# A change to a kernel

A Trainium2 kernel in raw Bass. Each change is traced through the code before it is run; then its result is given, and at the end why.

## The inputs

The reference program's inputs, by name, type and shape:

~~~text
x: float32 [3125, 16]
src: int32 [103125]
dst: int32 [103125]
edge_attr_16: float32 [103125, 16]
edge_attr_6: float32 [103125, 6]
edge_type_8: int32 [103125]
L0_gnn_W1: float32 [16, 48]
L0_gnn_b1: float32 [48]
L0_gnn_W2: float32 [48, 32]
L0_gnn_b2: float32 [32]
L0_gnn_Wfc: float32 [32, 16]
L0_gnn_bfc: float32 [16]
L1_gnn_kW1: float32 [6, 128]
L1_gnn_kb1: float32 [128]
L1_gnn_kW2: float32 [128, 128]
L1_gnn_kb2: float32 [128]
L1_gnn_kW3: float32 [128, 256]
L1_gnn_kb3: float32 [256]
L1_gnn_root_W: float32 [4, 16, 16]
L1_gnn_root_b: float32 [4, 16]
L2_gnn_W1: float32 [8, 16, 32]
L2_gnn_root1: float32 [16, 32]
L2_gnn_b1: float32 [32]
L2_gnn_W2: float32 [8, 32, 16]
L2_gnn_root2: float32 [32, 16]
L2_gnn_b2: float32 [16]
L3_gnn_W_msg: float32 [16, 256]
L3_gnn_b_msg: float32 [256]
L3_gnn_W_attn: float32 [16, 256]
L3_gnn_b_attn: float32 [256]
~~~

## The kernel

This version passes the check below. Parts that the changes do not touch are left out, as marked.

~~~python
from contextlib import ExitStack
# ... lines 2 to 7 stand in the diff
ACT = mybir.ActivationFunctionType
AX_X = mybir.AxisListType.X
P = 128
N, E, LAT = 3125, 103125, 16
NP, NT = 125, 25
COLS = -(-E // P)
CH = 26
NCH = COLS // CH
HALF = NCH // 2
PAIRS = CH // 2
REL = 8
KD = 128
DEPTH = 4
EPS = 1e-5
BIG = 3.0e38
SKIP = 4096
J3 = 13
N3 = COLS // J3
# ... lines 26 to 31 stand in the diff
    body(1, 1)
    with eng.Fori(1, HALF) as turn:
        body(turn * 2, 0)
        body(turn * 2 + 1, 1)
    body(NCH - 1, 0)
def over_chunks3(eng, body):
    body(0, 0)
    body(1, 1)
    with eng.Fori(1, N3 // 2 - 1) as turn:
        body(turn * 2, 0)
        body(turn * 2 + 1, 1)
    body(N3 - 2, 0)
    body(N3 - 1, 1)
def known(k):
# ... lines 46 to 52 stand in the diff
            return ctx.enter_context(nc.sbuf_tensor(name, shape, dt))
        def sem(name):
            return ctx.enter_context(nc.semaphore(name))
        def dram(name, shape, dt=F32):
            return nc.dram_tensor(name, shape, dt, kind="Internal").ap()
        table16 = dram("table16", [N, 16])
        table32 = dram("table32", [N, 32])
        rel32 = dram("rel32", [N * REL, 32])
        rel16 = dram("rel16", [N * REL, 16])
        sums16 = dram("sums16", [P * COLS, 16])
        sums32 = dram("sums32", [P * COLS, 32])
        dst_rows = dram("dst_rows", [P, COLS])
# ... lines 65 to 70 stand in the diff
        notstart = sb("notstart", [P, COLS])
        weight = sb("weight", [P, COLS])
        spans = sb("spans", [P, N])
        ident = sb("ident", [P, P])
        last_edge = sb("last_edge", [NP, NT], I32)
        has = sb("has", [NP, NT])
# ... lines 77 to 79 left out
        X = sb("X", [NP, NT, 16])
# ... lines 81 to 87 left out
        kW1s = sb("kW1s", [6, KD]); kW2s = sb("kW2s", [KD, KD]); kW3s = sb("kW3s", [KD, CC])
        kb1s = sb("kb1s", [KD, 1]); kb2s = sb("kb2s", [KD, 1])
        kb3s = sb("kb3s", [1, CC]); kb3p = sb("kb3p", [1, 3, CC], BF16); kb3r = sb("kb3r", [1, 2, CC])
        kb3w = sb("kb3w", [3, 2, CC], BF16)
        ones3 = sb("ones3", [3, P], BF16)
        rootWs = sb("rootWs", [16, DEPTH, 16]); rootbs = sb("rootbs", [NP, DEPTH, 16])
        RW1s = sb("RW1s", [16, REL, 32]); Rroot1s = sb("Rroot1s", [16, 32]); Rb1s = sb("Rb1s", [NP, 32])
# ... lines 95 to 111 stand in the diff
                v = v.rearrange("p (a b c) -> p a b c", a=shape[0], b=shape[1])
            return v
        rows = [[carve(P, CH, 32) for _ in range(2)] for _ in range(1)][0]
        scan_in = carve(P, 32, CH + 1)
# ... lines 116 to 130 stand in the diff
        dstf = carve(P, COLS)
        typei = carve(P, COLS, dt=I32)
        typef = carve(P, COLS)
        nextsame = carve(P, COLS)
        relf = [carve(P, COLS) for _ in range(REL)]
        relsum = [carve(P, COLS) for _ in range(REL)]
        back = carve(P, COLS)
        total = carve(P, COLS)
# ... lines 139 to 145 stand in the diff
        hits = carve(NP, COLS); hits_n = carve(P, N + 1)
        small = carve(P, 64)
        firstrow_i = carve(P, P, dt=I32); lastrow_i = carve(P, P, dt=I32)
        firstrow = carve(P, P); lastrow = carve(P, P)
        iota_c = carve(P, P, dt=I32); colno = carve(P, P)
# ... lines 151 to 161 left out
        at[0] = 0
# ... lines 163 to 173 left out
        at[0] = 0
# ... lines 175 to 181 left out
        at[0] = AFTER_PEAK
        node_att = carve(NP, NT, 2 * CC)
        nohas = carve(NP, NT)
        at[0] = 2 * CC * (J3 + 1) * 2
        summed = carve(NP, NT, 16); summed2 = carve(NP, NT, 16)
        colfirst, collast, nextfirst, spanval, partno, ones1, spaneq, spanneg = (small[:, i:i + 1] for i in range(8))
        ps = ctx.enter_context(nc.psum_tensor("ps", [P, 8, 512], F32))
# ... lines 189 to 191 left out
        table_written = sem("table_written")
        index_loaded = [sem(f"index_loaded{s}") for s in range(2)]
        gathered = [sem(f"gathered{s}") for s in range(2)]
        paced = sem("paced")
        rows_taken = sem("rows_taken")
# ... lines 197 to 210 left out
        to_sqrt = sem("to_sqrt"); sqrt_done = sem("sqrt_done")
        to_gelu = sem("to_gelu"); gelu_done = sem("gelu_done")
        ea_loaded = [sem(f"ea_loaded{s}") for s in range(2)]
# ... lines 214 to 219 stand in the diff
        ends_counted = sem("ends_counted")
        pre_pe = sem("pre_pe"); pre_pe2 = sem("pre_pe2"); pre_pool = sem("pre_pool")
# ... lines 222 to 243 left out
        def dense_out(bank, width, t):
            per = 512 // width
            return ps[0:NP, bank + t // per, (t % per) * width:(t % per + 1) * width]
        def dense_all(bank, width):
            per = 512 // width
            for t0 in range(0, NT, per):
                n = min(per, NT - t0)
                yield t0, n, ps[0:NP, bank + t0 // per, 0:n * width].rearrange("p (t c) -> p t c", c=width)
# ... lines 252 to 259 stand in the diff
            (W1s[:, :], W1), (W2s[:, :], W2), (Wfcs[:, :], Wfc),
            (kW1s[:, :], kW1), (kW2s[:, :], kW2), (kW3s[:, :], kW3),
            (kb1s[:, :], kb1.rearrange("(p a) -> p a", a=1)), (kb2s[:, :], kb2.rearrange("(p a) -> p a", a=1)),
            (kb3s[:, :], kb3.rearrange("(a n) -> a n", a=1)),
# ... lines 264 to 276 left out
        def _(sp):
            for to, frm in LOADS:
                sp.dma_start(to, frm).then_inc(loaded, 16)
            sp.wait_ge(nexti_cleared, 1)
            sp.dma_start(nexti[0:P - 1, :], ends[0:1, 1:P].rearrange("a p -> p a")).then_inc(pre_dma, 16)
            sp.wait_ge(kb3_split, 1)
            for i in range(3):
                for j in range(2):
                    sp.dma_start(kb3w[i:i + 1, j, :], kb3p[0:1, i, :]).then_inc(pre_dma, 16)
            sp.wait_ge(dstf_made, 1)
            sp.dma_start(dst_rows, dstf[:, :]).then_inc(pre_dma, 16)
            sp.wait_ge(relidx_made, 1)
            sp.dma_start(rel_index, srci[:, :]).then_inc(pre_dma, 16)
            sp.wait_ge(endidx_made, 1)
# ... lines 291 to 296 stand in the diff
                idx_v = indices[st].rearrange("p (k u) -> p k u", u=CH)
                ea_v = eaT.rearrange("c (k n) -> c k n", k=NCH)
                sp.wait_ge(table_ready, st + 1)
                if kind == "weighted":
                    w = 256 if C == 32 else 128
                    sp.wait_ge(y_taken, NT * (st - 5))
                    sp.dma_start(tables[st].rearrange("(p t r) c -> p (t r c)", t=NT, r=REL),
                                 ysb[:, :, 0:w].rearrange("p t c -> p t c")).then_inc(table_written, 16)
                elif C == 32:
                    sp.dma_start(tables[st].rearrange("(p t) c -> p t c", t=NT), feat[:, :, 0:32]).then_inc(table_written, 16)
# ... lines 307 to 336 stand in the diff
            sp.dma_start(table16.rearrange("(p t) c -> p t c", t=NT), X[:, :, :]).then_inc(table_written, 16)
            for half_, (w, b) in enumerate(((Wa, ba), (Wm, bm))):
# ... lines 339 to 351 left out
            def load3(k, s):
                before = not known(k) or k >= 2
                if before:
                    sp.wait_ge(x_gathered[s], half(k) * (16 * J3))
# ... lines 356 to 367 left out
            sp.dma_start(node_att, attn_table.rearrange("(p t) c -> p t c", t=NT)[:, :, CC:3 * CC]).then_inc(tail_dma, 16)
# ... lines 369 to 372 left out
        def _(pool):
            nc.gpsimd.iota(iota_n, [[1, N + 1]], base=0, channel_multiplier=0).then_inc(pre_pool, 1)
# ... lines 375 to 381 left out
            pool.wait_ge(pre_dma, 16 * 9)
# ... lines 383 to 387 left out
            for st, (name, C, kind) in enumerate(STAGES[:upto]):
                ib = [16 * (HALF + 1) * st, 16 * HALF * st]
                pool.wait_ge(table_written, 16 * (st + 1))
                def body(k, s):
                    pool.wait_ge(index_loaded[s], half(k) * 16 + (ib[s] + 16))
                    if kind == "mlp":
                        if not isinstance(k, int) or k >= 2:
                            pool.wait_ge(prod_done, k * PAIRS + (NCH * PAIRS * (st - 2) - PAIRS))
                    elif not isinstance(k, int) or k >= 2:
                        taken = st if st < 2 else st - DEPTH
                        pool.wait_ge(rows_taken, k + (NCH * taken - 1))
# ... lines 399 to 405 stand in the diff
                            .then_inc(gathered[s], 16)
                over_chunks(pool, body)
                pool.wait_ge(stored[0], 16 * (HALF + 1) * (st + 1))
                pool.wait_ge(stored[1], 16 * HALF * (st + 1))
# ... lines 410 to 413 left out
            pool.wait_ge(table_written, 16 * 9)
# ... lines 415 to 428 left out
            def body3(k, s):
# ... lines 430 to 434 left out
                if not known(k) or k >= 1:
                    pool.wait_ge(end_loaded[1 - s], half(k + 1) * 16)
                    pool.wait_ge(rows_made, k * 3)
                if not known(k) or k + 2 < N3:
                    pool.wait_ge(scored, k * J3 + J3)
                    pool.wait_ge(L3_loaded[s], half(k) * 48 + 96)
# ... lines 441 to 453 left out
            nc.gpsimd.indirect_dma_start(own, None, attn_table, bass.IndirectOffsetOnAxis(fix_index[:, :], 0),
                                         bounds_check=N - 1, oob_is_err=False).then_inc(tail_gather, 16)
            pool.wait_ge(fixed, 1)
            nc.gpsimd.indirect_dma_start(attn_table, bass.IndirectOffsetOnAxis(fix_index[:, :], 0), both, None,
                                         bounds_check=N - 1, oob_is_err=False).then_inc(tail_scatter, 16)
        @block.scalar
        def _(act):
            def dense_copies(d):
                cin = DENSE[d][0]
                for g in range(NG):
# ... lines 464 to 467 left out
                    nc.scalar.activation(featT[0:cin, g * GROUP * NP:g * GROUP * NP + n], ps[0:cin, g % 2, 0:n],
                                         ACT.Copy).then_inc(featT_ready, 1)
            def sqrt(n):
# ... lines 471 to 476 stand in the diff
            sqrt(2)
            for d in range(DEPTH):
# ... lines 479 to 499 stand in the diff
            for n, d in enumerate((7, 8)):
                if upto <= 6 + n:
# ... lines 502 to 504 left out
                for t in range(NT):
                    act.wait_ge(y_ready, NT * n + t + 1)
                    nc.scalar.activation(ysb[:, t, 0:w], ps[0:NP, 2 + t % 2, 0:w], ACT.Copy).then_inc(y_taken, 1)
# ... lines 508 to 511 left out
            def make_neg(k, s):
                act.wait_ge(L3_loaded[s], half(k) * 48 + 48)
# ... lines 514 to 545 left out
        def _(pe):
# ... lines 547 to 554 left out
            nc.tensor.matmul(ps[:, 7, REL:2 * REL], intake2, lastf[:, 1, :], start=True, stop=True).then_inc(pre_pe, 1)
            def dense(d):
# ... lines 557 to 572 left out
                if d in REL_W:
                    n = d - 7
                    W, width = REL_W[d]
                    for t in range(NT):
                        if NT * n + t >= 2:
# ... lines 578 to 583 stand in the diff
                for t in range(NT):
                    m = nc.tensor.matmul(dense_out(span_bank(C), C, t), spans[:, t:t + NT * (NP - 1) + 1:NT], last,
                                         start=True, stop=True)
                m.then_inc(spans_summed, 1)
            for st, (name, C, kind) in enumerate(STAGES[:upto]):
                if kind == "mlp":
# ... lines 590 to 631 stand in the diff
                if st == 0:
                    dense(0)
# ... lines 634 to 639 left out
            def body3(k, s):
                pe.wait_ge(L3_loaded[s], half(k) * 48 + 48)
# ... lines 642 to 665 left out
        def _(dve):
            v = nc.vector
            n_made = [0]
            def step(ins):
                ins.then_inc(made, 1)
                n_made[0] += 1
                dve.wait_ge(made, n_made[0])
# ... lines 673 to 682 left out
            v.tensor_copy(dstf, dsti).then_inc(dstf_made, 1)
            dve.wait_ge(dstf_made, 1)
            step(v.tensor_copy(colfirst, dstf[:, 0:1]))
            step(v.tensor_copy(collast, dstf[:, COLS - 1:COLS]))
            dve.wait_ge(pre_pool, 5)
            step(v.tensor_copy(node_row, iota_n))
# ... lines 689 to 694 stand in the diff
            dve.wait_ge(pre_pe, 1)
            step(v.tensor_copy(rowno_f, ps[0:NP, 6, 0:NT + 1]))
            v.tensor_copy(rowno, rowno_f).then_inc(rowno_made, 1)
# ... lines 698 to 716 left out
            dve.wait_ge(pre_dma, 16 * 9)
# ... lines 718 to 721 left out
            step(v.tensor_scalar(spans[:, :], node_row[:, 0:N], spanneg, None, ALU.is_equal))
            step(v.tensor_copy(endf, nextsame))
            step(v.tensor_copy(endf[:, COLS - 1:COLS], spaneq))
            step(v.scalar_tensor_tensor(out=endf, in0=endf, scalar=float(SKIP), in1=dstf, op0=ALU.mult, op1=ALU.add))
# ... lines 726 to 731 stand in the diff
            step(v.memset(prevlast_row[:, 0:1], 0.0))
            step(v.tensor_tensor(prevlast_row[:, 1:P], lastrow[:, 0:P - 1], firstrow[:, 1:P], ALU.is_equal))
            step(v.tensor_tensor(wholerow, wholerow, prevlast_row, ALU.mult))
            step(v.tensor_scalar(chain[:, :], wholerow, -1.0, BIG, ALU.add, ALU.mult))
            step(v.tensor_scalar(wholerow, node_row[:, 0:P], partno, None, ALU.is_equal))
# ... lines 737 to 764 left out
            for r in range(REL):
                step(v.scalar_tensor_tensor(out=back, in0=isfirst, scalar=inout[:, 0, r:r + 1], in1=relsum[r],
                                            op0=ALU.mult, op1=ALU.add))
                step(v.scalar_tensor_tensor(out=total, in0=islast, scalar=inout[:, 1, r:r + 1], in1=back,
                                            op0=ALU.mult, op1=ALU.add))
                step(v.scalar_tensor_tensor(out=back, in0=total, scalar=-1.0, in1=relf[r], op0=ALU.add, op1=ALU.mult))
# ... lines 771 to 777 stand in the diff
                return b.unsqueeze(1).broadcast_to([NP, n, c])
            n_sqrt = [0]
# ... lines 780 to 807 left out
            def edge_sums(st, C, kind):
                taken = st if st < 2 else st - DEPTH
                sin = scan_in.rearrange("p a b -> p (a b)")[:, 0:C * (CH + 1)]
                sfl = scan_flag.rearrange("p a b -> p (a b)")[:, 0:C * (CH + 1)]
                sout = scan_out.rearrange("p a b -> p (a b)")[:, 0:C * (CH + 1)]
# ... lines 813 to 818 stand in the diff
                    r = rows[s].rearrange("p a b -> p (a b)")[:, 0:CH * C].rearrange("p (u c) -> p u c", c=C)
                    o = scanned_rows[s].rearrange("p a b -> p (a b)")[:, 0:CH * C].rearrange("p (u c) -> p u c", c=C)
                    flags = notstart[:, :].rearrange("p (k u) -> p k u", u=CH)[:, k, :]
                    if not isinstance(k, int) or k0 + k >= 1:
                        dve.wait_ge(scanned, k + k0)
# ... lines 824 to 830 stand in the diff
                                q = k * PAIRS + i
                                dve.wait_ge(w_ready, q + (q0 + 1))
                                if not isinstance(q, int) or q0 + q >= 2:
                                    dve.wait_ge(reduced, q + (q0 - 1))
                                v.tensor_tensor(prod[b].rearrange("p t (i o) -> p t i o", i=16),
                                                ps[:, b, :].rearrange("p (t i o) -> p t i o", t=2, i=16),
                                                r[:, 2 * i:2 * i + 2, :].unsqueeze(3).broadcast_to([P, 2, 16, 16]),
                                                ALU.mult).then_inc(prod_done, 1)
                            if i:
                                q = k * PAIRS + i - 1
                                dve.wait_ge(prod_done, q + (q0 + 1))
                                v.tensor_reduce(sin3[:, :, 2 * i - 1:2 * i + 1].rearrange("p o t -> p t o"),
                                                prod[1 - b].rearrange("p t (i o) -> p t o i", i=16), AX_X, ALU.add)\
# ... lines 844 to 850 stand in the diff
                            v.tensor_tensor(to, r, w.unsqueeze(2).broadcast_to([P, CH, C]), ALU.mult).then_inc(rows_taken, 1)
                        else:
                            v.tensor_copy(to, r).then_inc(rows_taken, 1)
                        dve.wait_ge(rows_taken, k + (NCH * taken + 1))
# ... lines 855 to 860 left out
                    v.tensor_copy(sin3[:, :, 0:1], sout3[:, :, CH:CH + 1]).then_inc(carried, 1)
                    sb0 = 16 * ((HALF + 1) if s == 0 else HALF) * st
# ... lines 863 to 870 stand in the diff
            v.tensor_tensor(f16, X[:, :, :], over_t(dinv[:, :], 16), ALU.mult).then_inc(table_ready, 1)
            edge_sums(0, 16, "plain")
            a = finish_sums(0, 16)
            step(v.tensor_tensor(a, a, f16, ALU.add))
            dve.wait_ge(table_written, 16)
# ... lines 876 to 892 left out
            dve.wait_ge(table_written, 32)
# ... lines 894 to 898 left out
            for d in range(DEPTH):
# ... lines 900 to 910 left out
                dve.wait_ge(table_written, 16 * (st + 1))
# ... lines 912 to 917 left out
            if upto > 6:
# ... lines 919 to 925 left out
                dve.wait_ge(table_written, 16 * 7)
# ... lines 927 to 950 left out
            def score(k, s):
                dve.wait_ge(x_gathered[s], half(k) * (16 * J3) + 16 * J3)
                if not known(k) or k >= 2:
                    dve.wait_ge(rows_made, k * 3 - 3)
                for u in range(J3):
                    dve.wait_ge(wa_ready, k * J3 + (u + 1))
                    to = scores[s].rearrange("p a (i o u) -> p a i o u", i=16, o=16)[:, :, :, :, u + 1]
# ... lines 958 to 960 left out
            def attend(k, s):
# ... lines 962 to 971 left out
                v.tensor_tensor(e3[s][:, :, 1:U], e3[s][:, :, 1:U], p3[:, :, 1:U], ALU.subtract).then_inc(risen, 1)
# ... lines 973 to 976 left out
                v.tensor_tensor(d3[:, :, 1:U], d3[:, :, 1:U], p3[:, :, 1:U], ALU.subtract).then_inc(decayed, 1)
# ... lines 978 to 993 left out
            v.tensor_tensor(riseT, lastT[:, 0, :], peakT, ALU.subtract).then_inc(tail_dve, 1)
# ... lines 995 to 997 left out
            v.tensor_tensor(xT[:, :, 1:P], xT[:, :, 1:P], kT[:, :, 1:P], ALU.subtract).then_inc(tail_dve, 1)
# ... lines 999 to 1014 left out
            v.tensor_tensor(ea_, own[:, 0:CC], both[:, 0:CC], ALU.subtract).then_inc(tail_dve, 1)
            v.tensor_tensor(eb_, cin[:, 0, :], both[:, 0:CC], ALU.subtract).then_inc(tail_dve, 1)
# ... lines 1017 to 1025 left out
            den, num = node_att[:, :, 0:CC], node_att[:, :, CC:2 * CC]
            step(v.tensor_tensor(den, den, over_t(nohas, CC), ALU.add))
            step(v.reciprocal(den, den))
            step(v.tensor_tensor(num, num, den, ALU.mult))
            step(v.tensor_reduce(summed, num.rearrange("p t (i o) -> p t o i", i=16), AX_X, ALU.add))
# ... lines 1031 to 1037 stand in the diff
def kernel(**inputs):
    import numpy as _np
    import concourse.bacc as _bacc
    from concourse.bass_utils import run_bass_kernel_spmd as _run
    a = {k: _np.asarray(v) for k, v in inputs.items()}
    pad = P * COLS - E
    def edges(v, fill):
# ... lines 1045 to 1050 stand in the diff
    a["efT"] = _np.concatenate([a["efT"], _np.ones((1, COLS * P), a["efT"].dtype)])
    nc = _bacc.Bacc("TRN2", target_bir_lowering=False, num_devices=1)
    arrays, args = {}, []
    for name in _INS:
        v = _np.ascontiguousarray(a[name])
        arrays["in_" + name] = v
        args.append(nc.dram_tensor("in_" + name, v.shape, mybir.dt.from_np(v.dtype), kind="ExternalInput").ap())
# ... lines 1058 to 1061 left out
~~~

## The check

Each version is built for the chip and then run in the instruction-level simulator with its race detector on. The run must end, and the outputs must be finite and agree with the reference within bounds. A version can fail by a data race, a semaphore race, a deadlock, NaN or inf, wrong values, a read of memory that it has not written, or a refusal by the build. The simulator fills memory that was never written with NaN and refuses most reads of bytes that still belong to an earlier tile. The race detector takes semaphore waits and drains, with what follows from them, as order. Queue order serves between TensorE's matmuls and transposes, except in the row-tile case below; on another engine it does not order a compute instruction's write after an earlier compute instruction's read, whatever the distance. It also counts as data races, when nothing orders them, two engines on one PSUM bank and 32-partition quadrant, reads included; two matmuls from different row tiles of one tiling mode into one bank and quadrant; and two Pool instructions in which different Q7 cores both read or both write the same 16 partitions, the cores being counted from each operand's start partition. A wait on an engine's compute instruction covers its earlier compute instructions. Most reads of SBUF or PSUM bytes last written under another tensor's name are refused, padding included.

## Change 1, to the kernel above

~~~diff
--- before.py
+++ after.py
@@ -2,6 +2,7 @@
 import concourse.bass as bass
 from concourse import mybir
 F32 = mybir.dt.float32
+F16 = mybir.dt.float16
 BF16 = mybir.dt.bfloat16
 I32 = mybir.dt.int32
 ALU = mybir.AluOpType
@@ -26,6 +27,12 @@
 CC = 256
 STAGES = [("gcn1", 16, "plain"), ("gcn2", 32, "plain")] + [(f"nnconv{i}", 16, "mlp") for i in range(DEPTH)] \
     + [("rgcn1", 32, "weighted"), ("rgcn2", 16, "weighted")]
+NEAR, FAR = 5, 5
+BLOCK = NEAR * P
+PICK = {"gcn1": (10, 2), "gcn2": (12, 4)}
+PICK.update({f"nnconv{i}": (8, 2) for i in range(DEPTH)})
+MAXPICK = max(m for m, _ in PICK.values())
+assert BLOCK * FAR >= N
 assert NP * NT == N and NCH * CH == COLS and N3 * J3 == COLS and NCH % 2 == 1
 def over_chunks(eng, body):
     body(0, 0)
@@ -46,7 +53,7 @@
     return isinstance(k, int)
 def half(k):
     return k // 2
-def build(nc, x, src, dst, ends, etype, eaT, efT, W1, b1, W2, b2, Wfc, bfc, kW1, kb1, kW2, kb2, kW3, kb3,
+def build(nc, x, src, srcT, dst, ends, etype, eaT, efT, W1, b1, W2, b2, Wfc, bfc, kW1, kb1, kW2, kb2, kW3, kb3,
           rootW, rootb, RW1, Rroot1, Rb1, RW2, Rroot2, Rb2, Wm, bm, Wa, ba, out, upto=9):
     with ExitStack() as ctx:
         def sb(name, shape, dt=F32):
@@ -65,6 +72,8 @@
         end_index = dram("end_index", [P, COLS], I32)
         neg_flags = dram("neg_flags", [P, COLS])
         attn_table = dram("attn_table", [N, 3 * CC])
+        pick_index = dram("pick_index", [COLS * P], F16)
+        h2_dram = dram("h2_dram", [KD, COLS * P])
         rel_index = dram("rel_index", [P, COLS], I32)
         tables = [table16, table32] + [table16] * DEPTH + [rel32, rel16]
         indices = [src] * (2 + DEPTH) + [rel_index] * 2
@@ -95,17 +104,23 @@
         RW2s = sb("RW2s", [32, REL, 16]); Rroot2s = sb("Rroot2s", [32, 16]); Rb2s = sb("Rb2s", [NP, 16])
         index = sb("index", [P, 2, CH], I32)
         ARENA = 40700
+        pick_mask = sb("pick_mask", [P, COLS, FAR], BF16)
+        lanes = sb("lanes", [P, NEAR])
         arena = sb("arena", [P, ARENA])
         at = [0]
         def carve(parts, *shape, dt=F32):
             n = 1
             for d in shape:
                 n *= d
+            full = n
+            if dt in (BF16, F16):
+                n = (n + 1) // 2
             v = arena[0:parts, at[0]:at[0] + n]
             at[0] += n
             assert at[0] <= ARENA, at[0]
             if dt != F32:
                 v = v.bitcast(dt)
+                v = v[:, 0:full]
             if len(shape) == 2:
                 v = v.rearrange("p (a b) -> p a b", a=shape[0])
             if len(shape) == 3:
@@ -116,15 +131,23 @@
         scan_flag = carve(P, 32, CH + 1)
         scan_out = carve(P, 32, CH + 1)
         scanned_rows = [carve(P, CH, 32) for _ in range(2)]
-        eaTs = [carve(6, CH * P) for _ in range(2)]
         h1s = [carve(KD, 2 * P) for _ in range(2)]
-        h2s = [carve(KD, 2 * P) for _ in range(2)]
+        h2s = [carve(KD, CH * P) for _ in range(2)]
+        hot = [carve(P, NEAR, MAXPICK * P, dt=BF16) for _ in range(2)]
+        table_f = carve(P, FAR * NEAR, 32)
+        table_r = carve(P, FAR * NEAR, 32)
+        table_p = [carve(P, FAR * NEAR, 32, dt=BF16) for _ in range(3)]
+        pick_in = [carve(P, MAXPICK * P, dt=F16) for _ in range(2)]
+        kept = [carve(P, 480) for _ in range(2)]
         prod = [carve(P, 2, CC) for _ in range(2)]
         agg = carve(NP, NT, 32)
         feat = carve(NP, NT, 48)
         tmp = carve(NP, NT, 48)
         featT = carve(48, N)
         stat = sb("stat", [NP, 4, NT]); stat3 = sb("stat3", [1, 1])
+        late = at[0]
+        eaTs = [carve(6, CH * P) for _ in range(2)]
+        at[0] = late
         ysb = carve(NP, NT, CC)
         at[0] = 0
         dsti = carve(P, COLS, dt=I32)
@@ -139,7 +162,8 @@
         isfirst = carve(P, COLS)
         islast = carve(P, COLS)
         idxf = carve(P, COLS)
-        srci = carve(P, COLS, dt=I32)
+        srci = carve(P, COLS, dt=I32); srcTi = carve(P, COLS, dt=I32)
+        far = carve(P, COLS); srcTf = carve(P, COLS); pick_f16 = carve(P, COLS, dt=F16)
         iota_n = carve(P, N + 1, dt=I32)
         node_row = carve(P, N + 1)
         edge_rows = [carve(NP, COLS) for _ in range(2)]
@@ -214,6 +238,10 @@
         h1_ready = sem("h1_ready"); h1_made = sem("h1_made")
         h2_ready = sem("h2_ready"); h2_made = sem("h2_made")
         w_ready = sem("w_ready"); prod_done = sem("prod_done"); reduced = sem("reduced")
+        pickidx_made = sem("pickidx_made"); table_back = sem("table_back"); parts_made = sem("parts_made")
+        pick_loaded = [sem(f"pick_loaded{s}") for s in range(2)]
+        hot_made = sem("hot_made"); picked = sem("picked"); masked = sem("masked"); kept_rows = sem("kept_rows")
+        h2_stored = [sem(f"h2_stored{s}") for s in range(2)]; h2_loaded = [sem(f"h2_loaded{s}") for s in range(2)]
         pre_dma = sem("pre_dma"); pre_gather = [sem("pre_gather0"), sem("pre_gather1")]
         nexti_cleared = sem("nexti_cleared"); kb3_split = sem("kb3_split"); dstf_made = sem("dstf_made")
         relidx_made = sem("relidx_made"); rowno_made = sem("rowno_made"); below_made = sem("below_made")
@@ -252,8 +280,17 @@
         block = ctx.enter_context(nc.Block())
         def span_bank(width):
             return 6
+        def gather_base(st):
+            cols = sum(CH - PICK.get(STAGES[i][0], (0, 0))[0] for i in range(st))
+            return [16 * cols * (HALF + 1), 16 * cols * HALF]
+        def pick_groups(st):
+            m, groups = PICK[STAGES[st][0]]
+            per = m // groups
+            return [(g, CH - m + g * per, per, (2 if STAGES[st][2] == "mlp" else 0) + g) for g in range(groups)]
+        def groups_before(st):
+            return NCH * sum(PICK.get(STAGES[i][0], (0, 0))[1] for i in range(st))
         LOADS = [
-            (dsti[:, :], dst), (typei[:, :], etype), (srci[:, :], src),
+            (dsti[:, :], dst), (typei[:, :], etype), (srci[:, :], src), (srcTi[:, :], srcT),
             (firstrow_i[:, :], ends[0:1, :].broadcast_to([P, P])),
             (lastrow_i[:, :], ends[1:2, :].broadcast_to([P, P])),
             (X[:, :, :], x.rearrange("(p t) c -> p t c", t=NT)),
@@ -291,6 +328,9 @@
             sp.dma_start(end_index, endi).then_inc(pre_dma, 16)
             sp.wait_ge(negf_made, 1)
             sp.dma_start(neg_flags, negf).then_inc(pre_dma, 16)
+            sp.wait_ge(pickidx_made, 1)
+            sp.dma_start(pick_index.rearrange("(p j) -> p j", p=P), pick_f16).then_inc(pre_dma, 16)
+            sp.wait_ge(pre_dma, 16 * 12)
             for st, (name, C, kind) in enumerate(STAGES[:upto]):
                 sums = sums16 if C == 16 else sums32
                 sums_v = sums.rearrange("(p k u) c -> p k (u c)", k=NCH, u=CH)
@@ -307,30 +347,61 @@
                 else:
                     sp.dma_start(tables[st].rearrange("(p t) c -> p t c", t=NT),
                                  (nodes if st else feat)[:, :, 0:16]).then_inc(table_written, 16)
+                m, _ = PICK.get(name, (0, 0))
+                D = CH - m
+                if m:
+                    sp.wait_ge(table_written, 16 * (st + 1))
+                    full = N // P
+                    tf = table_f.rearrange("p a b -> p (a b)")[:, 0:FAR * NEAR * C].rearrange("p (b c) -> p b c", c=C)
+                    sp.dma_start(tf[:, 0:full, :], tables[st][0:full * P, :].rearrange("(b p) c -> p b c", p=P))\
+                        .then_inc(table_back, 16)
+                    sp.dma_start(tf[0:N - full * P, full, :], tables[st][full * P:N, :]).then_inc(table_back, 16)
                 ib = [16 * (HALF + 1) * st, 16 * HALF * st]
-                gb = [16 * CH * (HALF + 1) * st, 16 * CH * HALF * st]
+                gb = gather_base(st)
+                pick_v = pick_index.rearrange("(a k n) -> a k n", a=1, k=NCH)
+                h2_v = h2_dram.rearrange("c (k n) -> c k n", k=NCH)
                 def store(k, s):
                     sp.wait_ge(rows_scanned, NCH * st + k + 1)
                     sp.dma_start(sums_v[:, k, :], scanned_rows[s][:, 0:CH * C // 32, :].rearrange("p a b -> p (a b)"))\
                         .then_inc(stored[s], 16)
                 def body(k, s):
                     if not isinstance(k, int) or k >= 2:
-                        sp.wait_ge(gathered[s], half(k) * (16 * CH) + gb[s])
+                        sp.wait_ge(gathered[s], half(k) * (16 * D) + gb[s])
                     elif st:
                         sp.wait_ge(gathered[s], gb[s])
                     sp.dma_start(index[:, s, :], idx_v[:, k, :]).then_inc(index_loaded[s], 16)
+                    if m:
+                        if not known(k) or st or k >= 2:
+                            sp.wait_ge(hot_made, k * NEAR + (NEAR * NCH * st - NEAR))
+                    if st == 0 and (not known(k) or k >= 2):
+                        sp.wait_ge(h1_ready, k * PAIRS - PAIRS)
                     if kind == "mlp":
-                        d = st - 2
-                        if not isinstance(k, int) or k >= 2:
-                            sp.wait_ge(h1_ready, k * PAIRS + (NCH * PAIRS * d - PAIRS))
-                        elif d:
-                            sp.wait_ge(h1_ready, NCH * PAIRS * d)
+                        if not known(k) or k >= 2:
+                            sp.wait_ge(w_ready, k * PAIRS + (NCH * PAIRS * (st - 2) - PAIRS))
+                        elif st > 2:
+                            sp.wait_ge(w_ready, NCH * PAIRS * (st - 2))
+                        elif k == 0:
+                            sp.wait_ge(h2_stored[0], 16 * (HALF + 1))
+                            sp.wait_ge(h2_stored[1], 16 * HALF)
+                    if m:
+                        sp.dma_start(pick_in[s][:, 0:m * P], pick_v[:, k, D * P:CH * P].broadcast_to([P, m * P]))\
+                            .then_inc(pick_loaded[s], 16)
+                    if st == 0:
                         sp.dma_start(eaTs[s], ea_v[:, k, :]).then_inc(ea_loaded[s], 16)
+                        if not known(k) or k >= 1:
+                            store_h2(k - 1, 1 - s)
+                    if kind == "mlp":
+                        sp.dma_start(h2s[s], h2_v[:, k, :]).then_inc(h2_loaded[s], 16)
                     if not isinstance(k, int) or k >= 2:
                         store(k - 2, s)
                 if st:
                     sp.wait_ge(agg_gathered, 16 * NT * st)
+                def store_h2(k, s):
+                    sp.wait_ge(h2_made, k * PAIRS + PAIRS)
+                    sp.dma_start(h2_v[:, k, :], h2s[s]).then_inc(h2_stored[s], 16)
                 over_chunks(sp, body)
+                if st == 0:
+                    store_h2(NCH - 1, 0)
                 store(NCH - 2, 1)
                 store(NCH - 1, 0)
             sp.wait_ge(table_ready, 9)
@@ -399,7 +470,7 @@
                     if not isinstance(k, int):
                         pool.wait_ge(paced, k + (1 + (NCH - 3) * st - 2))
                         nc.gpsimd.tensor_tensor(pace[0:1, 0:1], pace[0:1, 1:2], pace[0:1, 1:2], ALU.add).then_inc(paced, 1)
-                    for u in range(CH):
+                    for u in range(CH - PICK.get(name, (0, 0))[0]):
                         r = rows[s].rearrange("p a b -> p (a b)")
                         nc.gpsimd.indirect_dma_start(r[:, u * C:(u + 1) * C], None, tables[st],
                                                      bass.IndirectOffsetOnAxis(index[:, s, u:u + 1], 0))\
@@ -471,6 +542,25 @@
                 act.wait_ge(to_sqrt, n)
                 nc.scalar.activation(stat[:, 3, :], stat[:, 2, :], ACT.Sqrt).then_inc(sqrt_done, 1)
             sqrt(1)
+            def make_h1(q, b):
+                act.wait_ge(h1_ready, q + 1)
+                nc.scalar.activation(h1s[b], ps[:, 2 + b, 0:2 * P], ACT.Gelu_apprx_tanh, bias=kb1s[:, 0:1]).then_inc(h1_made, 1)
+            def make_h2(q, b, s, i):
+                act.wait_ge(h2_ready, q + 1)
+                nc.scalar.activation(h2s[s][:, i * 2 * P:(i + 1) * 2 * P], ps[:, 4 + b, 0:2 * P], ACT.Gelu_apprx_tanh,
+                                     bias=kb2s[:, 0:1]).then_inc(h2_made, 1)
+            def mlp(k, s):
+                for i in range(PAIRS):
+                    b = (PAIRS * s + i) % 2
+                    make_h1(k * PAIRS + i, b)
+                    if i:
+                        make_h2(k * PAIRS + (i - 1), 1 - b, s, i - 1)
+                    elif not known(k) or k:
+                        make_h2(k * PAIRS - 1, 1 - b, 1 - s, PAIRS - 1)
+                    if i == 0 and (not known(k) or k >= 2):
+                        act.wait_ge(h2_stored[s], half(k) * 16)
+            over_chunks(act, mlp)
+            make_h2(NCH * PAIRS - 1, (NCH * PAIRS - 1) % 2, 0, PAIRS - 1)
             dense_copies(0)
             dense_copies(1)
             dense_copies(2)
@@ -479,21 +569,6 @@
                 if upto <= 2 + d:
                     return
                 dense_copies(3 + d)
-                q0 = NCH * PAIRS * d
-                def make_h1(q, b):
-                    act.wait_ge(h1_ready, q + (q0 + 1))
-                    nc.scalar.activation(h1s[b], ps[:, 2 + b, 0:2 * P], ACT.Gelu_apprx_tanh, bias=kb1s[:, 0:1]).then_inc(h1_made, 1)
-                def make_h2(q, b):
-                    act.wait_ge(h2_ready, q + (q0 + 1))
-                    nc.scalar.activation(h2s[b], ps[:, 4 + b, 0:2 * P], ACT.Gelu_apprx_tanh, bias=kb2s[:, 0:1]).then_inc(h2_made, 1)
-                def body(k, s):
-                    for i in range(PAIRS):
-                        b = (PAIRS * s + i) % 2
-                        make_h1(k * PAIRS + i, b)
-                        if not (isinstance(k, int) and k == 0 and i == 0):
-                            make_h2(k * PAIRS + (i - 1), 1 - b)
-                over_chunks(act, body)
-                make_h2(NCH * PAIRS - 1, (NCH * PAIRS - 1) % 2)
                 act.wait_ge(to_gelu, d + 1)
                 nc.scalar.activation(nodes[:, :, :], tmp[:, :, 0:16], ACT.Gelu_apprx_tanh).then_inc(gelu_done, 1)
             sqrt(3)
@@ -578,6 +653,37 @@
                             pe.wait_ge(y_taken, NT * n + t - 1)
                         nc.tensor.matmul(ps[0:NP, 2 + t % 2, 0:width], featT[0:cin, t * NP:(t + 1) * NP], W,
                                          start=True, stop=True).then_inc(y_ready, 1)
+            def picks(st, k, s):
+                name, C, kind = STAGES[st]
+                m, groups = PICK[name]
+                calls = []
+                def tile(g, per, bank, t):
+                    def go():
+                        if g == 0 and t == 0:
+                            pe.wait_ge(hot_made, k * NEAR + (NEAR * NCH * st + NEAR))
+                        if t == 0:
+                            before = groups_before(st) + g + 1 - groups
+                            if not known(k) or k * groups + before > 0:
+                                pe.wait_ge(masked, k * groups + before)
+                        to = ps[:, bank, t * FAR * C:(t + 1) * FAR * C]
+                        c = g * per + t
+                        for near in range(NEAR):
+                            for q in range(3):
+                                part = table_p[q].rearrange("p a b -> p (a b)")[:, 0:FAR * NEAR * C]\
+                                    .rearrange("p (n x) -> p n x", n=NEAR)
+                                mm = nc.tensor.matmul(to, hot[s][:, near, c * P:(c + 1) * P], part[:, near, :],
+                                                      start=(near == 0 and q == 0), stop=(near == NEAR - 1 and q == 2))
+                        if t == per - 1:
+                            mm.then_inc(picked, 1)
+                    return go
+                for g, c0, per, bank in pick_groups(st):
+                    for t in range(per):
+                        calls.append(tile(g, per, bank, t))
+                return calls
+            def start_picks(st):
+                pe.wait_ge(parts_made, 3 * st + 3)
+                for tile in picks(st, 0, 0):
+                    tile()
             def span_sums(st, C):
                 pe.wait_ge(rows_scanned, NCH * (st + 1))
                 last = scanned_rows[0].rearrange("p a b -> p (a b)")[:, (CH - 1) * C:CH * C]
@@ -590,42 +696,57 @@
                     d = st - 2
                     dense(3 + d)
                     q0 = NCH * PAIRS * d
-                    def first(q, b, s, i):
-                        if not isinstance(q, int) or q0 + q >= 2:
-                            pe.wait_ge(h1_made, q + (q0 - 1))
-                        nc.tensor.matmul(ps[:, 2 + b, 0:2 * P], kW1s[:, :], eaTs[s][:, i * 2 * P:(i + 1) * 2 * P],
-                                         start=True, stop=True).then_inc(h1_ready, 1)
-                    def second(q, b):
-                        pe.wait_ge(h1_made, q + (q0 + 1))
-                        if not isinstance(q, int) or q0 + q >= 2:
-                            pe.wait_ge(h2_made, q + (q0 - 1))
-                        nc.tensor.matmul(ps[:, 4 + b, 0:2 * P], kW2s[:, :], h1s[b], start=True, stop=True).then_inc(h2_ready, 1)
-                    def third(q, b):
-                        pe.wait_ge(h2_made, q + (q0 + 1))
+                    def third(q, b, s, i):
                         if not isinstance(q, int) or q0 + q >= 2:
                             pe.wait_ge(prod_done, q + (q0 - 1))
                         nc.tensor.matmul(ps[:, b, :], ones3[:, :], kb3w[:, :, :].rearrange("p a b -> p (a b)"),
                                          start=True, stop=False, skip_group_check=True)
                         for j in range(2):
-                            m = nc.tensor.matmul(ps[:, b, j * CC:(j + 1) * CC], h2s[b][:, j * P:(j + 1) * P], kW3s[:, :],
+                            m = nc.tensor.matmul(ps[:, b, j * CC:(j + 1) * CC], h2s[s][:, (2 * i + j) * P:(2 * i + j + 1) * P], kW3s[:, :],
                                                  start=False, stop=(j == 1), skip_group_check=True)
                         m.then_inc(w_ready, 1)
+                    start_picks(st)
                     def body(k, s):
                         lb = [16 * (HALF + 1) * d, 16 * HALF * d]
-                        pe.wait_ge(ea_loaded[s], half(k) * 16 + (lb[s] + 16))
+                        pe.wait_ge(h2_loaded[s], half(k) * 16 + (lb[s] + 16))
+                        tiles = picks(st, k + 1, 1 - s) if not known(k) or k + 1 < NCH else []
+                        for i in range(PAIRS):
+                            third(k * PAIRS + i, (PAIRS * s + i) % 2, s, i)
+                            if i >= PAIRS - 1 - len(tiles) and tiles and i < PAIRS - 1:
+                                tiles[i - (PAIRS - 1 - len(tiles))]()
+                    over_chunks(pe, body)
+                if st == 0:
+                    start_picks(st)
+                    def first(q, b, s, i):
+                        if not known(q) or q >= 2:
+                            pe.wait_ge(h1_made, q - 1)
+                        nc.tensor.matmul(ps[:, 2 + b, 0:2 * P], kW1s[:, :], eaTs[s][:, i * 2 * P:(i + 1) * 2 * P],
+                                         start=True, stop=True).then_inc(h1_ready, 1)
+                    def second(q, b):
+                        pe.wait_ge(h1_made, q + 1)
+                        if not known(q) or q >= 2:
+                            pe.wait_ge(h2_made, q - 1)
+                        nc.tensor.matmul(ps[:, 4 + b, 0:2 * P], kW2s[:, :], h1s[b], start=True, stop=True).then_inc(h2_ready, 1)
+                    def body0(k, s):
+                        pe.wait_ge(ea_loaded[s], half(k) * 16 + 16)
+                        tiles = picks(0, k + 1, 1 - s) if not known(k) or k + 1 < NCH else []
                         for i in range(PAIRS):
                             b = (PAIRS * s + i) % 2
                             q = k * PAIRS + i
                             first(q, b, s, i)
-                            if not (isinstance(k, int) and q < 1):
+                            if not (known(k) and q < 1):
                                 second(k * PAIRS + (i - 1), 1 - b)
-                            if not (isinstance(k, int) and q < 2):
-                                third(k * PAIRS + (i - 2), b)
-                    over_chunks(pe, body)
-                    Q = NCH * PAIRS
-                    second(Q - 1, (Q - 1) % 2)
-                    third(Q - 2, (Q - 2) % 2)
-                    third(Q - 1, (Q - 1) % 2)
+                            if i >= 3 and i - 3 < len(tiles):
+                                tiles[i - 3]()
+                    over_chunks(pe, body0)
+                    second(NCH * PAIRS - 1, (NCH * PAIRS - 1) % 2)
+                if st == 1:
+                    start_picks(st)
+                    def body1(k, s):
+                        if not known(k) or k + 1 < NCH:
+                            for tile in picks(1, k + 1, 1 - s):
+                                tile()
+                    over_chunks(pe, body1)
                 if kind == "weighted":
                     dense(st + 1)
                 span_sums(st, C)
@@ -689,6 +810,18 @@
             v.tensor_scalar(hits_n, node_row, collast, None, ALU.is_gt).then_inc(below_made, 1)
             step(v.tensor_copy(typef, typei))
             step(v.tensor_copy(total, srci))
+            step(v.tensor_copy(srcTf, srcTi))
+            step(v.memset(pick_mask[:, :, :], 0.0))
+            step(v.tensor_scalar(far, total, float(BLOCK), None, ALU.is_ge))
+            for i in range(2, FAR):
+                step(v.scalar_tensor_tensor(out=far, in0=total, scalar=float(BLOCK * i), in1=far, op0=ALU.is_ge, op1=ALU.add))
+            for i in range(FAR):
+                step(v.tensor_scalar(pick_mask[:, :, i], far, float(i), None, ALU.is_equal))
+            step(v.tensor_scalar(far, srcTf, float(BLOCK), None, ALU.is_ge))
+            for i in range(2, FAR):
+                step(v.scalar_tensor_tensor(out=far, in0=srcTf, scalar=float(BLOCK * i), in1=far, op0=ALU.is_ge, op1=ALU.add))
+            v.scalar_tensor_tensor(out=pick_f16, in0=far, scalar=-float(BLOCK), in1=srcTf, op0=ALU.mult, op1=ALU.add)\
+                .then_inc(pickidx_made, 1)
             step(v.scalar_tensor_tensor(out=idxf, in0=total, scalar=float(REL), in1=typef, op0=ALU.mult, op1=ALU.add))
             v.tensor_copy(srci, idxf).then_inc(relidx_made, 1)
             step(v.tensor_copy(want, want_i))
@@ -726,6 +859,8 @@
             v.tensor_copy(endi, endf).then_inc(endidx_made, 1)
             v.tensor_scalar(negf, notstart[:, :], -1.0, BIG, ALU.add, ALU.mult).then_inc(negf_made, 1)
             step(v.tensor_copy(partno, part_i))
+            for i in range(NEAR):
+                step(v.tensor_scalar(lanes[:, i:i + 1], partno, float(P * i), None, ALU.add))
             step(v.tensor_copy(firstrow, firstrow_i))
             step(v.tensor_copy(lastrow, lastrow_i))
             step(v.tensor_tensor(wholerow, firstrow, lastrow, ALU.is_equal))
@@ -771,7 +906,7 @@
                 step(v.tensor_tensor(weight[:, :], weight[:, :], back, ALU.add))
             step(v.tensor_scalar(weight[:, :], weight[:, :], 1.0, None, ALU.max))
             step(v.reciprocal(weight[:, :], weight[:, :]))
-            dve.wait_ge(pre_dma, 16 * 11)
+            dve.wait_ge(pre_dma, 16 * 12)
             def over_t(a, c):
                 return a.unsqueeze(2).broadcast_to([NP, NT, c])
             def over_c(b, n, c):
@@ -813,6 +948,57 @@
                 sin3, sfl3, sout3 = (a.rearrange("p (c u) -> p c u", u=CH + 1) for a in (sin, sfl, sout))
                 q0 = NCH * PAIRS * (st - 2)
                 k0 = NCH * st
+                name = STAGES[st][0]
+                m, groups = PICK.get(name, (0, 0))
+                D = CH - m
+                gb = gather_base(st)
+                def make_hot(k, s):
+                    dve.wait_ge(pick_loaded[s], half(k) * 16 + (16 * ((HALF + 1) if s == 0 else HALF) * st + 16))
+                    if not known(k) or k >= 2 or st:
+                        dve.wait_ge(picked, k * groups + (groups_before(st) - (groups if (not known(k) or k >= 2) else k * groups)))
+                    for near in range(NEAR):
+                        v.tensor_scalar(hot[s][:, near, 0:m * P], pick_in[s][:, 0:m * P], lanes[:, near:near + 1], None,
+                                        ALU.is_equal).then_inc(hot_made, 1)
+                def keep(k, s):
+                    r = rows[s].rearrange("p a b -> p (a b)")[:, 0:CH * C].rearrange("p (u c) -> p u c", c=C)
+                    mask = pick_mask[:, :, :].rearrange("p (k u) f -> p k u f", u=CH)
+                    gb_ = groups_before(st)
+                    for g, c0, per, bank in pick_groups(st):
+                        dve.wait_ge(picked, k * groups + (gb_ + g + 1))
+                        kk = kept[g % 2][:, 0:per * FAR * C]
+                        if not known(k) or k * groups + gb_ + g >= 2:
+                            dve.wait_ge(kept_rows, k * groups + (gb_ + g - 1))
+                        v.tensor_tensor(kk.rearrange("p (u f c) -> p u f c", u=per, f=FAR),
+                                        ps[:, bank, 0:per * FAR * C].rearrange("p (u f c) -> p u f c", u=per, f=FAR),
+                                        mask[:, k, c0:c0 + per, :].unsqueeze(3).broadcast_to([P, per, FAR, C]),
+                                        ALU.mult).then_inc(masked, 1)
+                        dve.wait_ge(masked, k * groups + (gb_ + g + 1))
+                        v.tensor_reduce(r[:, c0:c0 + per, :], kk.rearrange("p (u f c) -> p u c f", u=per, f=FAR),
+                                        AX_X, ALU.add).then_inc(kept_rows, 1)
+                if m:
+                    if st == 0:
+                        pass
+                    dve.wait_ge(table_back, 32 * (st + 1))
+                    tf, tr = (a.rearrange("p a b -> p (a b)")[:, 0:FAR * NEAR * C].rearrange("p (f n c) -> p n f c", n=NEAR, c=C)
+                              for a in (table_f, table_r))
+                    tp = [a.rearrange("p a b -> p (a b)")[:, 0:FAR * NEAR * C].rearrange("p (n f c) -> p n f c", n=NEAR, c=C)
+                          for a in table_p]
+                    def part(q, frm):
+                        for near in range(NEAR):
+                            i_ = v.tensor_copy(tp[q][:, near], frm[:, near])
+                            if near < NEAR - 1:
+                                step(i_)
+                        i_.then_inc(parts_made, 1)
+                        dve.wait_ge(parts_made, 3 * st + q + 1)
+                    def rest(q, frm):
+                        for near in range(NEAR):
+                            step(v.tensor_tensor(tr[:, near], frm[:, near], tp[q][:, near], ALU.subtract))
+                    part(0, tf)
+                    rest(0, tf)
+                    part(1, tr)
+                    rest(1, tr)
+                    part(2, tr)
+                    make_hot(0, 0)
                 step(v.memset(sfl3[:, :, 0:1], 0.0))
                 v.memset(sin3[:, :, 0:1], 0.0).then_inc(carried, 1)
                 def body(k, s):
@@ -824,7 +1010,9 @@
                     v.tensor_scalar(sfl3[:, :, 1:CH + 1], flags.unsqueeze(1).broadcast_to([P, C, CH]), 1.0, None,
                                     ALU.mult).then_inc(flags_made, 1)
                     if kind == "mlp":
-                        dve.wait_ge(gathered[s], half(k) * (16 * CH) + (16 * CH * ((HALF + 1) if s == 0 else HALF) * st + 16 * CH))
+                        dve.wait_ge(gathered[s], half(k) * (16 * D) + (gb[s] + 16 * D))
+                        if m:
+                            dve.wait_ge(kept_rows, k * groups + (groups_before(st) + groups))
                         for i in range(PAIRS + 1):
                             b = (PAIRS * s + i) % 2
                             if i < PAIRS:
@@ -844,7 +1032,9 @@
                                     .then_inc(reduced, 1)
                         dve.wait_ge(reduced, k * PAIRS + (q0 + PAIRS))
                     else:
-                        dve.wait_ge(gathered[s], half(k) * (16 * CH) + (16 * CH * ((HALF + 1) if s == 0 else HALF) * st + 16 * CH))
+                        dve.wait_ge(gathered[s], half(k) * (16 * D) + (gb[s] + 16 * D))
+                        if m:
+                            dve.wait_ge(kept_rows, k * groups + (groups_before(st) + groups))
                         to = sin3[:, :, 1:CH + 1].rearrange("p c u -> p u c")
                         if kind == "weighted":
                             w = weight[:, :].rearrange("p (k u) -> p k u", u=CH)[:, k, :]
@@ -863,8 +1053,17 @@
                     if not isinstance(k, int) or k >= 2 or st:
                         dve.wait_ge(stored[s], half(k) * 16 + sb0)
                     v.tensor_copy(o, sout3[:, :, 1:CH + 1].rearrange("p c u -> p u c")).then_inc(rows_scanned, 1)
-                over_chunks(dve, body)
+                def chunk(k, s):
+                    if m and (not known(k) or k + 1 < NCH):
+                        make_hot(k + 1, 1 - s)
+                    body(k, s)
+                    if m and (not known(k) or k + 1 < NCH):
+                        keep(k + 1, 1 - s)
+                if m:
+                    keep(0, 0)
+                over_chunks(dve, chunk)
                 dve.wait_ge(carried, k0 + NCH + st + 1)
+            step(v.memset(table_f.rearrange("p a b -> p (a b)"), 0.0))
             root(v.tensor_scalar(stat[:, 2, :], deg[:, :], 1.0, None, ALU.add))
             step(v.tensor_copy(dinv[:, :], stat[:, 1, :]))
             f16 = feat[:, :, 0:16]
@@ -1031,7 +1230,7 @@
             step(v.tensor_tensor(summed, summed, nodes[:, :, :], ALU.add))
             layernorm(summed, summed2)
             v.memset(stat3[:, :], 0.0).then_inc(out_done, 1)
-_INS = ["x", "src", "dst", "dst_ends", "edge_type_8", "eaT", "efT", "L0_gnn_W1", "L0_gnn_b1", "L0_gnn_W2", "L0_gnn_b2",
+_INS = ["x", "src", "srcT", "dst", "dst_ends", "edge_type_8", "eaT", "efT", "L0_gnn_W1", "L0_gnn_b1", "L0_gnn_W2", "L0_gnn_b2",
         "L0_gnn_Wfc", "L0_gnn_bfc", "L1_gnn_kW1", "L1_gnn_kb1", "L1_gnn_kW2", "L1_gnn_kb2", "L1_gnn_kW3",
         "L1_gnn_kb3", "L1_gnn_root_W", "L1_gnn_root_b", "L2_gnn_W1", "L2_gnn_root1", "L2_gnn_b1", "L2_gnn_W2",
         "L2_gnn_root2", "L2_gnn_b2", "L3_gnn_W_msg", "L3_gnn_b_msg", "L3_gnn_W_attn", "L3_gnn_b_attn"]
@@ -1045,6 +1244,7 @@
         tail = _np.full((pad,) + v.shape[1:], fill, v.dtype)
         return _np.concatenate([v, tail]).reshape((P, COLS) + v.shape[1:])
     a["src"], a["dst"], a["edge_type_8"] = edges(a["src"], 0), edges(a["dst"], N), edges(a["edge_type_8"], 0)
+    a["srcT"] = _np.ascontiguousarray(a["src"].T).reshape(P, COLS)
     a["dst_ends"] = _np.stack([a["dst"][:, 0], a["dst"][:, -1]])
     a["eaT"] = edges(a["edge_attr_6"], 0).transpose(2, 1, 0).reshape(6, COLS * P)
     a["efT"] = edges(a["edge_attr_16"], 0).transpose(2, 1, 0).reshape(16, COLS * P)
~~~

### Trace

**Step 1, inventory.**
- Constants: NEAR=FAR=5, BLOCK=640, and PICK (gcn1 10/2, gcn2 12/4, nnconv 8/2). `build` gains `srcT`.
- DRAM: `pick_index` (F16) and `h2_dram`. SBUF: `pick_mask`, `lanes`. `carve` handles 2-byte types.
- Arena: `h2s` grows to a chunk; `hot`, `table_f`, `table_r`, `table_p`, `pick_in`, `kept` are new; `eaTs` overlays `ysb`. The preamble gains `srcTi`, `far`, `srcTf`, `pick_f16`.
- Thirteen new semaphores, helper counts, one more load.
- SP: pick index store, table reload, pick loads, h2 store and reload.
- Pool: fewer gathers per chunk.
- ACT: the edge MLP's two gelus run once, in stage 0.
- PE: `picks` into banks 0..3 (plain) or 2..3 (mlp); first/second in stage 0, third in mlp stages.
- DVE: masks, lanes, table parts, `make_hot`, `keep`, `table_f` memset, `pre_dma` 12.
- Host: `srcT`.

**Step 2, space.** COLS=806, NCH=31, HALF=15. Main arena in words: 5920 through `scanned_rows`, 6432 after `h1s`, 13088 after `h2s`, 20768 after `hot`, 23568 after the tables, 25104 after `pick_in`, 26064 after `kept`, 30288 after prod/agg/feat/tmp, 33413 after `featT`. `eaTs` ends at 40069 and `ysb` at 39813, against 40700; the margin is 631 words. The preamble grows by 2821 words and reaches 37211 before the left-out carves, so its total cannot be formed. `pick_mask` adds 8060 bytes per partition; the printed large tensors (arena 162800, spans 12500, notstart and weight 6448) leave room under about 208 KiB.

**Step 3, index mapping.** `src.T` flat is column*128+partition. `pick_f16` holds src-640*far at most 639, exact in F16. `pick_v[:, k, D * P:CH * P]` gives n=u*128+p for the last m columns. Table block b=f*5+n holds row f*640+n*128+p; `"p (f n c) -> p n f c"` and the `lanes` value p+128n agree. `pick_mask` selects f from the untransposed src. Three bf16 parts recover an fp32 value closely.

**Step 4, unwritten rows.** 24*128=3072, so block 24 receives partitions 0..52 only. Does 0*NaN enter the matmul? `step(v.memset(table_f..., 0.0))` sits at engine level, before the first `edge_sums` and before `table_ready` reaches 1. SP reloads only after `table_ready` and `table_written`. In nnconv the columns 384..399 of partitions 53..127 hold gcn2 values, finite, under the same arena name, and index 3125 or above never occurs. No NaN source there.

**Step 5, preamble order.** `pre_dma` adds 1+6+1+1=9, then end_index, neg_flags, pick_index: 12. DVE and SP both wait 16*12, so `pick_index` is landed before its first read and `pick_f16` is stored before its bytes are reused. `far` is rewritten between `step` waits. Whether the load wait counts `LOADS` by length is in left-out lines.

**Step 6, hot and picks.** `make_hot(k)` for k>=2 waits picked >= (k-1)*groups+base: chunk k-2 has been consumed by PE. Stage 1, k=0 waits 62, all of gcn1's. SP reuses `pick_in[s]` after hot_made >= 5(k-1), again chunk k-2. At a new stage's k=0 the threshold omits chunk 30, which used slot 0; the earlier `table_ready` wait covers it, since DVE publishes that after chunk 30.
PE chunk k+1 group g waits masked >= (k+1)*groups+base+g+1-groups, which is chunk k's same group. Bank widths are 400, 480 and 320 words. Each tile starts a new group only after the previous tile in that bank stopped; the PSUM page of the Trainium skill says `first_mm` clears bits but leaves data, so finished tiles survive.

**Step 7, bank sharing.** Gcn1: picks 0,1; first 2,3; second 4,5. Gcn2 takes 2,3: can ACT still read bank 3 from h1? `second` of q=402 waited h1_made 403, so no. Mlp: third 0,1 and picks 2,3; third waits prod_done q-1. Spans use bank 6, and at C=32 bank 7 too. Dense output banks are left out; the removed body also used 2..5 during mlp, so a root result held through the stage was already elsewhere.

**Step 8, MLP in stage 0.** first(q) waits h1_made q-1, second(q) waits h2_made q-1: the bank's former reader is done. `make_h1(q)` overwrites `h1s[b]` read by second(q-2); first(q) follows that on PE, and matmuls complete in order according to the TensorE page of the Trainium skill, so h1_ready q+1 closes it. `make_h2` into chunk k begins at i=1, after `act.wait_ge(h2_stored[s], half(k) * 16)`; at k=2 that is 16, chunk 0's store. The last pair of chunk k-1 goes to 1-s before that wait. `eaTs` reload waits h1_ready (k-1)*13, chunk k-2.

**Step 9, deadlock.** SP body(1) issues pick and ea, then `store_h2(0)` waits h2_made 13. PE body0(0) at i=3 needs hot_made 10; DVE `chunk(0)` makes it at its head from pick_loaded[1], already issued. PE body0(1) runs first(13), second(12); ACT makes h2 12; the store proceeds. Middle k: SP body(k) emits its loads before waiting h2_made 13k, which needs only ea k and hot k. Last: after body0(30) PE runs second(402), ACT's final `make_h2` follows, then `store_h2(30)`. In mlp, PE tile at i=4 needs hot k+1, made by DVE before `body(k)`; SP's load for k+1 needs w_ready 13k, from chunk k-1. No cycle is found.

**Step 10, h2 reload.** Stage 2, k=0 waits both h2_stored totals, 256 and 240. Reload at k>=2 waits w_ready through chunk k-2; stages above 2 wait all. PE waits `h2_loaded` with lb. Same-slot loads are never both in flight, which answers the DMA page's warning about two DMAs on one semaphore.

**Step 11, rows and gathers.** `gather_base` sums CH-m over stages; DVE and SP use D alike. `keep(k)` writes columns D.. of `rows[s]` while Pool DMAs write 0..D-1: disjoint. The earlier DVE reads of chunk k-2 are covered by waits on rows_taken or reduced. `kept[g%2]` waits kept_rows of two groups before; the reduce waits masked. Body waits all kept_rows for its chunk.

**Step 12, operands.** bf16 by bf16 matmuls of 128x128 and 128x80 or 128x160 into fp32; one PSUM input in the masking multiply, PSUM never read by Pool; reduce output is fp32. All legal. `table_p` rewriting comes after the previous stage's last picked wait.

**Step 13, weighing.** No printed line gives a fault. The riskiest new access is the PE write of pick tiles into banks that DVE masks, closed by `pe.wait_ge(masked, k * groups + before)`. The residue is the left-out preamble space and the load count, which would point to a build refusal. The forecast is a pass.

Verdict before the run: it passes the check (chance of passing: 77 in 100).

### Result

The version passed the check.

## Why change 1 passed

A near version failed with a data race:

~~~text
RaceCondition: Single-core race (core 0)
READ(arena) without proper synchronization with prior op WRITE(arena) which is DVE instruction #241, but this READ is only synchronized with DVE instructions through #240.
Prior Instruction I-13480 : DVE TensorReduce wait:S[masked]>=2 out=[dt.float32@arena_set+336:[[40700, 128], [1, 80]]] in=[dt.float32@arena_set+25584:[[40700, 128], [80, 5], [1, 16], [16, 5]]] op=AluOpType.add axis=AxisListType.X  update:S[kept_rows]++1
Current Instruction I-13489 : DVE TensorCopy wait:S[gathered0]>=256 out=[dt.float32@arena_set+1665:[[40700, 128], [1, 26], [27, 16]]] in=[dt.float32@arena_set:[[40700, 128], [1, 416]]]  update:S[rows_taken]++1
~~~

From that version to this one:

~~~diff
--- before.py
+++ after.py
@@ -1012,4 +1012,6 @@
                     if kind == "mlp":
                         dve.wait_ge(gathered[s], half(k) * (16 * D) + (gb[s] + 16 * D))
+                        if m:
+                            dve.wait_ge(kept_rows, k * groups + (groups_before(st) + groups))
                         for i in range(PAIRS + 1):
                             b = (PAIRS * s + i) % 2
@@ -1032,4 +1034,6 @@
                     else:
                         dve.wait_ge(gathered[s], half(k) * (16 * D) + (gb[s] + 16 * D))
+                        if m:
+                            dve.wait_ge(kept_rows, k * groups + (groups_before(st) + groups))
                         to = sin3[:, :, 1:CH + 1].rearrange("p c u -> p u c")
                         if kind == "weighted":
~~~

The place that broke in the near version is the handoff inside DVE. `keep` ends with a `v.tensor_reduce` into `r[:, c0:c0 + per, :]` that bumps `kept_rows`, and `body` then reads all 26 columns of the same `rows[s]`. The two sit on one engine, and `gathered[s]` counts only the 16·D of Pool's gathers, so it says nothing about the picked columns.

In the passing version, `dve.wait_ge(kept_rows, k * groups + (groups_before(st) + groups))` stands in both branches. For chunk 0 of `gcn1` it is 2.

The near version lacks it. Its message names the pair. I-13480 is the TensorReduce of group 1, writing 80 elements at arena+336 (column 21·16) and reading `kept[1]` at 25584. I-13489 is the TensorCopy reading 416 elements from arena+0 after waiting only `gathered0>=256`, which is 16·16. It is ordered through DVE #240, the write being #241.

The rule comes from the message and from the Trainium skill's VectorE page: DVE's DRAIN does not make a same-engine read after write safe; a semaphore wait does. The named run stops in the plain branch. The mlp branch without that wait, where the products read `r`, is not run.

On a chip. No chip run of this version is shown, and a pass in the simulator leaves that open.

The trace in hindsight. The forecast was right. Step 11 decided it: "Body waits all kept_rows for its chunk" is the line the near version lacked, though step 13 ranked the `masked` wait as riskiest instead. Step 13 errs in one clause: only the preamble space would show as a build refusal, while a load count left one short would let its wait pass early, which is a race. The recounts agree: 40069 and 39813 against 40700, 37211 for the preamble, widths 400, 480 and 320, and h2_stored totals 256 and 240. Step 2's remaining preamble carves, step 5's load count and step 7's dense banks rested on left-out lines. The result settles the build's space and the load count, and that no bank conflict was reported in the simulator.

To carry over. When a second producer, here DVE's own reduce, fills part of a buffer that a gather's semaphore used to cover alone, check that each reader is also ordered after the new producer, by a wait that covers it or, on its own engine, an explicit drain, even on the same DVE queue.
